# A change to a kernel

A Trainium2 kernel in Tile for eight cores. Each change is traced through the code before it is run; then its result is given, and at the end why.

## The inputs

The reference program's inputs, by name, type and shape, before any split over the cores:

~~~text
L0_attn_a_x: bfloat16 [8, 512, 256]
L0_attn_a_Win: bfloat16 [256, 512]
L0_attn_a_bin_: bfloat16 [512]
L0_attn_a_Bp: bfloat16 [512, 16]
L0_attn_a_Cp: bfloat16 [16, 512]
L0_attn_a_Dp: bfloat16 [512]
L0_attn_a_Wout: bfloat16 [512, 256]
L0_attn_a_bout: bfloat16 [256]
L0_attn_b_Wqkv: bfloat16 [768, 256]
L0_attn_b_Wout: bfloat16 [256, 256]
L0_ffn_router_w: bfloat16 [16, 256]
L0_ffn_bias: bfloat16 [16]
L0_ffn_gate_w: bfloat16 [16, 256, 256]
L0_ffn_up_w: bfloat16 [16, 256, 256]
L0_ffn_down_w: bfloat16 [16, 256, 256]
L0_ffn_sh_gate_w: bfloat16 [256, 512]
L0_ffn_sh_up_w: bfloat16 [256, 512]
L0_ffn_sh_down_w: bfloat16 [512, 256]
~~~

## The kernel

This version passes the check below.

~~~python
import ml_dtypes
import numpy as np
import concourse.bass as bass
import concourse.tile as tile
from concourse import mybir
from concourse.kernels.custom_comms.mesh import tile_mesh_allgather_device
F32 = mybir.dt.float32
BF16 = mybir.dt.bfloat16
I32 = mybir.dt.int32
ACT = mybir.ActivationFunctionType
ALU = mybir.AluOpType
AX = mybir.AxisListType
P = 128
NBLK = 4
D = 256
E = 16
H = 16
CAP = 64
def input_shard_spec():
    return {"L0_attn_a_x": (("core_a", "core_b", "hbm"), None, None)}
def kernel(tc, ins, outs):
    nc = tc.nc
    out = outs[0]
    from contextlib import ExitStack
    with ExitStack() as es:
        const = es.enter_context(tc.sbuf_pool(name="const", bufs=1))
        wts = es.enter_context(tc.sbuf_pool(name="wts", bufs=1))
        act = es.enter_context(tc.sbuf_pool(name="act", bufs=1))
        work = es.enter_context(tc.sbuf_pool(name="work", bufs=4))
        small = es.enter_context(tc.sbuf_pool(name="small", bufs=2))
        sp = es.enter_context(tc.sbuf_pool(name="sp", bufs=2))
        psU = es.enter_context(tc.psum_pool(name="psU", bufs=4))
        psB = es.enter_context(tc.psum_pool(name="psB", bufs=1))
        psC = es.enter_context(tc.psum_pool(name="psC", bufs=2))
        i = np.arange(P)
        ex = i[None, :] - i[:, None]
        tabs = [np.eye(P), ex >= 0, ex > 0]
        for dlt in range(4):
            n = ex + P * dlt
            tabs.append(np.where(n >= 0, 0.9 ** np.maximum(n, 0).astype(np.float64), 0.0))
        cbf_np = np.concatenate([t.astype(np.float64) for t in tabs], axis=1).astype(ml_dtypes.bfloat16)
        par = (i // 16) % 2
        beat_np = np.where(np.arange(4)[None, :] < np.arange(4)[:, None], -1e-37, 0.0).reshape(1, 16).repeat(P, 0)
        cf_np = np.concatenate(
            [
                np.tile(np.arange(1, P + 1), (P, 1)),
                np.stack([(par == 0) * 0.25, (par == 1) * 0.25], 1),
                beat_np,
            ],
            axis=1,
        ).astype(np.float32)
        cbf_d = nc.inline_tensor(cbf_np, name="cbf_tab")
        cf_d = nc.inline_tensor(cf_np, name="cf_tab")
        x0 = act.tile([P, NBLK, D], BF16, name="x0")
        xsrc = ins["L0_attn_a_x"][0].rearrange("(b p) d -> p b d", p=P)
        nc.sync.dma_start(out=x0[:, 0:2], in_=xsrc[:, 0:2])
        nc.sync.dma_start(out=x0[:, 2:4], in_=xsrc[:, 2:4])
        cbf = const.tile([P, 7 * P], BF16, name="cbf")
        identt = const.tile([P, P], BF16, name="identt")
        nc.scalar.dma_start(out=identt[:], in_=cbf_d[:, 0:P])
        win = wts.tile([P, 2, 512], BF16, name="win")
        nc.scalar.dma_start(out=win[:], in_=ins["L0_attn_a_Win"][:, :].rearrange("(p k) f -> p k f", k=2))
        wouta = wts.tile([P, 4, D], BF16, name="wouta")
        nc.scalar.dma_start(out=wouta[:], in_=ins["L0_attn_a_Wout"][:, :].rearrange("(p k) f -> p k f", k=4))
        nc.scalar.dma_start(out=cbf[:, P:], in_=cbf_d[:, P:])
        cf = const.tile([P, cf_np.shape[1]], F32, name="cf")
        nc.scalar.dma_start(out=cf[:], in_=cf_d[:])
        ident = identt[:]
        tri = cbf[:, P : 2 * P]
        ustr = cbf[:, 2 * P : 3 * P]
        decay = cbf[:, 3 * P :].rearrange("p (d t) -> p d t", t=P)
        iota1 = cf[:, 0:P]
        pm = cf[:, P : P + 2]
        beat = cf[:, P + 2 : P + 18].rearrange("p (i j) -> p i j", i=4)
        mhalf_t = const.tile([P, 2], F32, name="mhalf_t")
        nc.vector.memset(mhalf_t[:], -0.5)
        mhalf = mhalf_t[:]
        onesrow = const.tile([1, P], BF16, name="onesrow")
        nc.vector.memset(onesrow[:], 1.0)
        onescol = const.tile([P, 1], BF16, name="onescol")
        nc.vector.memset(onescol[:], 1.0)
        cp = wts.tile([16, 512], BF16, name="cp")
        nc.gpsimd.dma_start(out=cp[:], in_=ins["L0_attn_a_Cp"][:, :])
        bp = wts.tile([P, 4, 16], BF16, name="bp")
        nc.gpsimd.dma_start(out=bp[:], in_=ins["L0_attn_a_Bp"][:, :].rearrange("(p k) j -> p k j", k=4))
        bin_ = wts.tile([P, 4], BF16, name="bin_")
        nc.gpsimd.dma_start(out=bin_[:], in_=ins["L0_attn_a_bin_"][:].rearrange("(p k) -> p k", k=4))
        dp = wts.tile([P, 4], BF16, name="dp")
        nc.gpsimd.dma_start(out=dp[:], in_=ins["L0_attn_a_Dp"][:].rearrange("(p k) -> p k", k=4))
        bout = wts.tile([1, D], BF16, name="bout")
        rw = wts.tile([E, D], BF16, name="rw")
        biasb = wts.tile([P, E], BF16, name="biasb")
        shg = wts.tile([P, 2, 512], BF16, name="shg")
        shu = wts.tile([P, 2, 512], BF16, name="shu")
        shd = wts.tile([P, 4, D], BF16, name="shd")
        wq = wts.tile([P, 6, D], BF16, name="wq")
        wo = wts.tile([P, 2, D], BF16, name="wo")
        nc.sync.dma_start(out=wq[:], in_=ins["L0_attn_b_Wqkv"][:, :].rearrange("(m p) d -> p m d", p=P))
        nc.sync.dma_start(out=shg[:], in_=ins["L0_ffn_sh_gate_w"][:, :].rearrange("(p k) f -> p k f", k=2))
        nc.sync.dma_start(out=shu[:], in_=ins["L0_ffn_sh_up_w"][:, :].rearrange("(p k) f -> p k f", k=2))
        nc.sync.dma_start(out=shd[:], in_=ins["L0_ffn_sh_down_w"][:, :].rearrange("(p k) f -> p k f", k=4))
        gw, uw, dw = [], [], []
        for j in range(E // 2):
            for lst, nm in ((gw, "gate"), (uw, "up"), (dw, "down")):
                w_ = wts.tile([P, 2, 2, D], BF16, name=f"{nm}{j}")
                nc.sync.dma_start(
                    out=w_[:], in_=ins[f"L0_ffn_{nm}_w"][2 * j : 2 * j + 2].rearrange("e (p k) f -> p e k f", k=2)
                )
                lst += [w_[:, 0], w_[:, 1]]
        nc.sync.dma_start(out=wo[:], in_=ins["L0_attn_b_Wout"][:, :].rearrange("(m p) d -> p m d", p=P))
        def transpose_to(dst, src_list):
            n = len(src_list)
            w = src_list[0].shape[0]
            pt = psC.tile([P, n * w], BF16, name="pt", tag="m")
            for i, s in enumerate(src_list):
                nc.tensor.transpose(pt[:, i * w : (i + 1) * w], s, ident[:w, :w])
            nc.scalar.copy(dst, pt[:])
        def ln_scale(xin, hf, keep=False):
            st = small.tile([P, 2, 6], F32, name="st")
            mv = small.tile([P, 2, 2], F32, name="mv")
            rs = small.tile([P, 2], F32, name="rs")
            for i in range(2):
                nc.vector.bn_stats(out=st[:, i], in_=xin[:, 2 * hf + i])
            for i in range(2):
                nc.vector.bn_aggr(out=mv[:, i], in_=st[:, i])
            nc.vector.tensor_scalar(out=rs[:], in0=mv[:, :, 1], scalar1=1e-5, scalar2=None, op0=ALU.add)
            nc.gpsimd.tensor_tensor(out=rs[:], in0=rs[:], in1=mhalf, op=ALU.pow)
            return mv, rs
        def ln_apply(xin, xnb, xnT, hf, mv, rs, engines=None):
            for i in range(2):
                b = 2 * hf + i
                nc.vector.tensor_scalar(
                    out=xnb[:, b], in0=xin[:, b], scalar1=mv[:, i, 0:1], scalar2=rs[:, i : i + 1], op0=ALU.subtract, op1=ALU.mult
                )
            for i in range(2):
                b = 2 * hf + i
                pt = psC.tile([P, 2, P], BF16, name="pt", tag="m")
                for k in range(2):
                    nc.tensor.transpose(pt[:, k], xnb[:, b, k::2], ident)
                dst = xnT[:, :, b * P : (b + 1) * P]
                if i == 0:
                    nc.vector.tensor_copy(out=dst, in_=pt[:])
                else:
                    nc.scalar.copy(dst, pt[:])
        def layernorm_T(xin, xnb, xnT, hf):
            ln_apply(xin, xnb, xnT, hf, *ln_scale(xin, hf))
        def route(xnT, blocks, nm):
            nb = len(blocks)
            lg = psC.tile([P, nb, E], F32, name="lg", tag="m")
            for i, b in enumerate(blocks):
                for k in range(2):
                    nc.tensor.matmul(
                        lg[:, i], lhsT=xnT[:, k, b * P : (b + 1) * P], rhs=rwt[:, k], start=(i == 0 and k == 0), stop=(i == nb - 1 and k == 1)
                    )
            v = nc.vector
            t = lambda n, *s, dt=F32: small.tile([P, *s], dt, name=f"{n}_{nb}", bufs=1)
            ex = t("ex", nb, E)
            nc.scalar.activation(ex[:], lg[:], ACT.Exp, scale=-1.0)
            v.tensor_scalar(out=ex[:], in0=ex[:], scalar1=1.0, scalar2=None, op0=ALU.add)
            sc = t("sc", nb, E)
            v.reciprocal(sc[:], ex[:])
            s = t("s", 4 * nb, 6)
            bias4 = biasb[:].rearrange("p (g j) -> p g j", j=4).unsqueeze(1)
            v.tensor_tensor(
                out=s[:, :, 0:4].rearrange("p (b g) j -> p b g j", b=nb), in0=sc[:].rearrange("p b (g j) -> p b g j", j=4),
                in1=bias4.to_broadcast([P, nb, 4, 4]), op=ALU.add,
            )
            v.tensor_copy(out=s[:, :, 4:6], in_=s[:, :, 0:2])
            s4 = s[:, :, 0:4]
            pr = t("pr", 4 * nb, 2, 4)
            v.tensor_tensor(out=pr[:, :, 0], in0=s4, in1=s[:, :, 1:5], op=ALU.add)
            v.tensor_tensor(out=pr[:, :, 1], in0=s4, in1=s[:, :, 2:6], op=ALU.add)
            gs = t("gs", nb, 4)
            v.tensor_reduce(
                out=gs[:].rearrange("p b g -> p (b g)"), in_=pr[:].rearrange("p q a j -> p q (a j)"), axis=AX.X, op=ALU.max
            )
            df = t("df", nb, 4, 4)
            v.tensor_tensor(
                out=df[:], in0=gs[:].unsqueeze(2).to_broadcast([P, nb, 4, 4]),
                in1=gs[:].unsqueeze(3).to_broadcast([P, nb, 4, 4]), op=ALU.subtract,
            )
            v.tensor_tensor(out=df[:], in0=df[:], in1=beat.unsqueeze(1).to_broadcast([P, nb, 4, 4]), op=ALU.is_gt)
            rk = t("rk", 4 * nb)
            v.tensor_reduce(out=rk[:].rearrange("p (b g) -> p b g", b=nb), in_=df[:], axis=AX.X, op=ALU.add)
            gm = t("gm", 4 * nb, dt=I32)
            v.tensor_scalar(out=gm[:], in0=rk[:], scalar1=1.5, scalar2=None, op0=ALU.is_lt)
            mk = t("mk", nb, E)
            nc.gpsimd.memset(mk[:], -1.0)
            v.copy_predicated(
                mk[:].rearrange("p b (g j) -> p (b g) j", j=4), gm[:].unsqueeze(2).to_broadcast([P, 4 * nb, 4]), s4
            )
            m8 = t("m8", nb, 8)
            v8 = t("v8", nb, 8)
            nc.gpsimd.memset(v8[:], 3e38)
            for i in range(nb):
                v.max(out=m8[:, i], in_=mk[:, i])
            v.tensor_copy(out=v8[:, :, 0:4], in_=m8[:, :, 0:4])
            rp = t("rp", nb, 24)
            pad = t("pad", nb, 24)
            nc.gpsimd.memset(pad[:, :, E:], 3e38)
            v.tensor_copy(out=pad[:, :, 0:E], in_=mk[:])
            for i in range(nb):
                v.match_replace(out=rp[:, i], in_to_replace=v8[:, i], in_values=pad[:, i], imm_value=-3e38)
            sgb = t("sgb", nb, E, dt=BF16)
            v.tensor_tensor(out=sgb[:], in0=rp[:, :, 0:E], in1=mk[:], op=ALU.not_equal)
            pq = psC.tile([P, nb, E], F32, name="pq", tag="m")
            nc.tensor.matmul(pq[:].rearrange("p b e -> p (b e)"), lhsT=ustr, rhs=sgb[:].rearrange("p b e -> p (b e)"), start=True, stop=True)
            q = act.tile([P, nb, E], F32, name=f"q{nm}")
            v.scalar_tensor_tensor(out=q[:], in0=pq[:], scalar=1.0, in1=sgb[:], op0=ALU.add, op1=ALU.mult)
            tw = t("tw", nb, E)
            v.tensor_tensor(out=tw[:], in0=sgb[:], in1=sc[:], op=ALU.mult)
            den = t("den", nb, 1)
            v.tensor_reduce(out=den[:, :, 0], in_=tw[:], axis=AX.X, op=ALU.add)
            v.tensor_scalar(out=den[:], in0=den[:], scalar1=1e-20, scalar2=None, op0=ALU.add)
            rec = t("rec", nb, 1)
            v.reciprocal(rec[:], den[:])
            cw = act.tile([P, nb, E], F32, name=f"cw{nm}")
            v.scalar_tensor_tensor(out=cw[:], in0=tw[:], scalar=1.25, in1=rec[:].to_broadcast([P, nb, E]), op0=ALU.mult, op1=ALU.mult)
            return q, cw
        def dispatch(xnb, q, cw, rnd, hf):
            pmat = sp.tile([P, 2, E, CAP], BF16, name="pmat")
            pc = sp.tile([P, 2, E, CAP], BF16, name="pc")
            xg = sp.tile([P, 2, E, 2, CAP], BF16, name="xg")
            pct = sp.tile([P, 2, 8, P], BF16, name="pct")
            for g in range(2):
                es_ = slice(8 * g, 8 * g + 8)
                for i in range(2):
                    nc.vector.tensor_tensor(
                        out=pmat[:, i, es_], in0=iota1[:, rnd * CAP : (rnd + 1) * CAP].unsqueeze(1).to_broadcast([P, 8, CAP]),
                        in1=q[i][:, es_].unsqueeze(2).to_broadcast([P, 8, CAP]), op=ALU.is_equal,
                    )
                    nc.gpsimd.tensor_tensor(
                        out=pc[:, i, es_], in0=pmat[:, i, es_], in1=cw[i][:, es_].unsqueeze(2).to_broadcast([P, 8, CAP]), op=ALU.mult
                    )
                for i in range(2):
                    for k in range(2):
                        pg = psU.tile([P, 8, CAP], F32, name="pg", tag="up")
                        nc.tensor.matmul(
                            pg[:].rearrange("p e s -> p (e s)"), lhsT=xnb[:, 2 * hf + i, k::2],
                            rhs=pmat[:, i, es_].rearrange("p e s -> p (e s)"), start=True, stop=True,
                        )
                        dst = xg[:, k, es_, i]
                        if k == 0:
                            nc.scalar.copy(dst, pg[:])
                        else:
                            nc.vector.tensor_copy(out=dst, in_=pg[:])
            return pmat, pc, xg, pct
        def scatter_T(pc, pct, i):
            pt = psC.tile([P, 8, P], BF16, name="pt", tag="m")
            for j in range(8):
                nc.tensor.transpose(pt[:, j], pc[:, i, 2 * j : 2 * j + 2].rearrange("p e s -> p (e s)"), ident)
            nc.scalar.copy(pct[:, i], pt[:])
        def glu_tile(ps, hh, mode):
            g = ps[:, 0]
            sg_ = work.tile([P, D], BF16, name="sg_")
            if mode == "silu":
                nc.scalar.activation(sg_[:], g, ACT.Silu)
                nc.vector.scalar_tensor_tensor(out=hh, in0=sg_[:], scalar=2.0, in1=ps[:, 1], op0=ALU.mult, op1=ALU.mult)
                return
            th = work.tile([P, D], F32, name="th")
            nc.scalar.activation(th[:], g, ACT.Tanh, scale=0.5)
            if mode == "pool":
                gs_ = work.tile([P, D], BF16, name="gs_")
                nc.scalar.copy(gs_[:], g)
                nc.gpsimd.tensor_scalar(out=th[:], in0=th[:], scalar1=1.0, scalar2=None, op0=ALU.add)
                nc.gpsimd.tensor_tensor(out=sg_[:], in0=th[:], in1=gs_[:], op=ALU.mult)
            else:
                nc.vector.scalar_tensor_tensor(out=sg_[:], in0=th[:], scalar=1.0, in1=g, op0=ALU.add, op1=ALU.mult)
            nc.vector.tensor_tensor(out=hh, in0=sg_[:], in1=ps[:, 1], op=ALU.mult)
        def shared_up(xnT, hf, mode):
            tok = slice(hf * 256, hf * 256 + 256)
            hs = act.tile([P, 4, D], BF16, name="hsh", bufs=2)
            for f in range(4):
                ps = psU.tile([P, 2, D], F32, name="ps", tag="up")
                for w in range(2):
                    for k in range(2):
                        nc.tensor.matmul(
                            ps[:, w], lhsT=(shg, shu)[w][:, k, f::4], rhs=xnT[:, k, tok],
                            start=(w == 0 and k == 0), stop=(w == 1 and k == 1),
                        )
                glu_tile(ps, hs[:, f], mode)
            return hs
        def experts(xnb, q, cw, rnd, hf, hs, mode, finish):
            first = [True]
            pmat, pc, xg, pct = dispatch(xnb, q, cw, rnd, hf)
            yield
            acc = psB.tile([P, 2, D], F32, name="acc", tag="acc")
            def add_to_acc(i, lhsT, rhs, last=False):
                nc.tensor.matmul(acc[:, i], lhsT=lhsT, rhs=rhs, start=first[0], stop=last)
                first[0] = False
            if hs is not None:
                for f in range(4):
                    for i in range(2):
                        add_to_acc(i, hs[:, f, i * P : (i + 1) * P], shd[:, f])
            hh_, ys = {}, {}
            def up(j):
                hh = work.tile([P, 2, 2, 2 * CAP], BF16, name="hh")
                for a in range(2):
                    e = 2 * j + a
                    ps = psU.tile([P, 2, 2, 2 * CAP], F32, name="ps", tag="up")
                    for w in range(2):
                        for f in range(2):
                            for k in range(2):
                                nc.tensor.matmul(
                                    ps[:, w, f], lhsT=(gw, uw)[w][e][:, k, f::2], rhs=xg[:, k, e].rearrange("p b s -> p (b s)"),
                                    start=(w == 0 and f == 0 and k == 0), stop=(w == 1 and f == 1 and k == 1),
                                )
                    glu_tile(ps[:].rearrange("p w f t -> p w (f t)"), hh[:, a].rearrange("p f t -> p (f t)"), mode)
                hh_[j] = hh
            def down(j):
                hh = hh_[j]
                py = psC.tile([P, 2, D], F32, name="py", tag="m")
                for i in range(2):
                    for f in range(2):
                        for a in range(2):
                            nc.tensor.matmul(
                                py[a * CAP : (a + 1) * CAP, i], lhsT=hh[:, a, f, i * CAP : (i + 1) * CAP], rhs=dw[2 * j + a][:, f],
                                start=(i == 0 and f == 0), stop=(i == 1 and f == 1),
                            )
                yy = work.tile([P, 2, D], BF16, name="yy")
                nc.any.tensor_copy(out=yy[:], in_=py[:])
                ys[j] = yy
            def comb(j):
                for i in range(2):
                    add_to_acc(i, pct[:, i, j], ys[j][:, i], last=(j == 7 and i == 1))
            up(0)
            yield
            up(1)
            scatter_T(pc, pct, 0)
            yield
            down(0)
            scatter_T(pc, pct, 1)
            for j in range(2, 10):
                if j < 8:
                    up(j)
                yield
                if j - 1 < 8:
                    down(j - 1)
                comb(j - 2)
                yield
            finish(acc)
        xnb0 = act.tile([P, NBLK, D], BF16, name="xnb0", tag="xnb", bufs=3)
        xnT0 = act.tile([P, 2, 512], BF16, name="xnT0", tag="xnT", bufs=3)
        xiT = act.tile([P, 4, 512], BF16, name="xiT")
        zz = act.tile([P, NBLK, D], BF16, name="zz")
        x1 = act.tile([P, NBLK, D], F32, name="x1", tag="xf", bufs=2)
        xnb1 = act.tile([P, NBLK, D], BF16, name="xnbm1", tag="xnb", bufs=3)
        xnT1 = act.tile([P, 2, 512], BF16, name="xnTm1", tag="xnT", bufs=3)
        cpt = wts.tile([P, 4, 16], BF16, name="cpt")
        gi = wts.tile([P, 4], F32, name="gi")
        wg = wts.tile([P, 4, D], BF16, name="wg")
        wd = wts.tile([P, 4, D], BF16, name="wd")
        rwt = wts.tile([P, 2, E], BF16, name="rwt")
        def inner(hf):
            tok = slice(hf * 256, hf * 256 + 256)
            for c2 in range(2):
                ps = psU.tile([P, 2, D], F32, name="ps", tag="up")
                for c in range(2):
                    for k in range(2):
                        nc.tensor.matmul(ps[:, c], lhsT=win[:, k, 2 * c2 + c :: 4], rhs=xnT0[:, k, tok], start=(c == 0 and k == 0), stop=(c == 1 and k == 1))
                for c in range(2):
                    cc = 2 * c2 + c
                    nc.scalar.activation(xiT[:, cc, tok], ps[:, c], ACT.Silu, bias=bin_[:, cc : cc + 1])
        def decay_in(hf):
            pz = psU.tile([P, 2, D], F32, name="pz", tag="up")
            for i in range(2):
                b = 2 * hf + i
                for c in range(4):
                    nc.tensor.matmul(pz[:, i], lhsT=xiT[:, c, b * P : (b + 1) * P], rhs=wg[:, c], start=(i == 0 and c == 0), stop=(i == 1 and c == 3))
            nc.vector.tensor_copy(out=zz[:, 2 * hf : 2 * hf + 2], in_=pz[:])
        def decay_out(hf):
            pa = psB.tile([P, 2, D], F32, name="acc", tag="acc")
            for i in range(2):
                b = 2 * hf + i
                for c in range(4):
                    nc.tensor.matmul(pa[:, i], lhsT=xiT[:, c, b * P : (b + 1) * P], rhs=wd[:, c], start=(i == 0 and c == 0), stop=False)
                nc.tensor.matmul(pa[:, i], lhsT=onesrow[:], rhs=bout[:], start=False, stop=False)
            for i in range(2):
                b = 2 * hf + i
                for kb in range(b + 1):
                    nc.tensor.matmul(pa[:, i], lhsT=decay[:, b - kb], rhs=zz[:, kb], start=False, stop=(i == 1 and kb == b))
            nc.vector.tensor_tensor(out=x1[:, 2 * hf : 2 * hf + 2], in0=pa[:], in1=x0[:, 2 * hf : 2 * hf + 2], op=ALU.add)
        vv = act.tile([P, NBLK, H, 17], BF16, name="vv")
        EN = mybir.EngineType
        startup = tc.manual_schedule(engines={EN.PE, EN.DVE, EN.Activation, EN.Pool})
        startup.__enter__()
        l0 = ln_scale(x0, 0)
        l1 = ln_scale(x0, 1)
        nc.gpsimd.dma_start(out=bout[:], in_=ins["L0_attn_a_bout"][:].rearrange("(o d) -> o d", o=1))
        nc.gpsimd.dma_start(out=rw[:], in_=ins["L0_ffn_router_w"][:, :])
        nc.gpsimd.dma_start(
            out=biasb[:], in_=ins["L0_ffn_bias"][:].rearrange("(o d) -> o d", o=1).to_broadcast([P, E])
        )
        nc.gpsimd.memset(vv[:, :, :, 16:17], 1.0)
        ln_apply(x0, xnb0, xnT0, 0, *l0)
        inner(0)
        ln_apply(x0, xnb0, xnT0, 1, *l1)
        transpose_to(cpt[:].rearrange("p k j -> p (k j)"), [cp[:, k::4] for k in range(4)])
        gp = small.tile([P, 4, 16], F32, name="gp")
        nc.vector.tensor_tensor(out=gp[:], in0=bp[:], in1=cpt[:], op=ALU.mult)
        nc.vector.tensor_reduce(out=gi[:], in_=gp[:], axis=AX.X, op=ALU.add)
        for k in range(4):
            nc.vector.tensor_scalar(out=wg[:, k], in0=wouta[:, k], scalar1=gi[:, k : k + 1], scalar2=None, op0=ALU.mult)
        for k in range(4):
            nc.vector.tensor_scalar(out=wd[:, k], in0=wouta[:, k], scalar1=dp[:, k : k + 1], scalar2=None, op0=ALU.mult)
        inner(1)
        decay_in(0)
        transpose_to(rwt[:].rearrange("p k e -> p (k e)"), [rw[:, k::2] for k in range(2)])
        decay_out(0)
        decay_in(1)
        l0 = ln_scale(x1, 0)
        decay_out(1)
        ln_apply(x1, xnb1, xnT1, 0, *l0)
        l1 = ln_scale(x1, 1)
        nc.vector.tensor_scalar(out=shd[:], in0=shd[:], scalar1=0.5, scalar2=None, op0=ALU.mult)
        hs10 = shared_up(xnT1, 0, "silu")
        ln_apply(x1, xnb1, xnT1, 1, *l1)
        startup.__exit__(None, None, None)
        q1, c1 = route(xnT1, (0, 1, 2, 3), "m1")
        x2 = act.tile([P, NBLK, D], F32, name="x2", tag="xf", bufs=2)
        wqT = wts.tile([P, 2, 768], BF16, name="wqT")
        woT = wts.tile([P, 2, D], BF16, name="woT")
        def attn_weights():
            for m in range(6):
                pt = psC.tile([P, 2, P], BF16, name="pt", tag="m")
                for k in range(2):
                    nc.tensor.transpose(pt[:, k], wq[:, m, k::2], ident)
                nc.any.tensor_copy(out=wqT[:, :, m * P : (m + 1) * P], in_=pt[:])
            for m in range(2):
                pt = psC.tile([P, 2, P], BF16, name="pt", tag="m")
                for k in range(2):
                    nc.tensor.transpose(pt[:, k], wo[:, m, k * P : (k + 1) * P], ident)
                nc.any.tensor_copy(out=woT[:, :, m * P : (m + 1) * P], in_=pt[:])
        xnbb = act.tile([P, NBLK, D], BF16, name="xnbb", tag="xnb", bufs=3)
        xnTb = act.tile([P, 2, 512], BF16, name="xnTb", tag="xnT", bufs=3)
        kT = act.tile([P, 2, 512], BF16, name="kT")
        qT = act.tile([P, 2, 2, 512], BF16, name="qT")
        x3 = act.tile([P, NBLK, D], F32, name="x3", tag="xf", bufs=2)
        def qkv(hf):
            layernorm_T(x2, xnbb, xnTb, hf)
            tok = slice(hf * 256, hf * 256 + 256)
            for m in range(2):
                pq = psC.tile([P, 2, D], F32, name="pq", tag="m")
                for w in range(2):
                    for k in range(2):
                        nc.tensor.matmul(
                            pq[:, w], lhsT=wqT[:, k, w * 256 + m * P : w * 256 + (m + 1) * P], rhs=xnTb[:, k, tok],
                            start=(w == 0 and k == 0), stop=(w == 1 and k == 1),
                        )
                for par in range(2):
                    nc.vector.tensor_scalar(out=qT[:, par, m, tok], in0=pq[:, 0], scalar1=pm[:, par : par + 1], scalar2=None, op0=ALU.mult)
                nc.any.tensor_copy(out=kT[:, m, tok], in_=pq[:, 1])
            pv = psC.tile([P, 2, D], F32, name="pv", tag="m")
            for i in range(2):
                b = 2 * hf + i
                for k in range(2):
                    nc.tensor.matmul(
                        pv[:, i], lhsT=xnTb[:, k, b * P : (b + 1) * P], rhs=wqT[:, k, 512:768], start=(i == 0 and k == 0), stop=(i == 1 and k == 1)
                    )
            nc.any.tensor_copy(
                out=vv[:, 2 * hf : 2 * hf + 2, :, 0:16], in_=pv[:].rearrange("p b (h d) -> p b h d", h=H)
            )
        po_of, left = {}, {}
        def att_tiles(hf):
            for qb in (2 * hf, 2 * hf + 1):
                nk = qb + 1
                n = 4 // nk if nk < 3 else 1
                rows = [[h for h in range(H) if (h % 8) // 2 == r] for r in range(4)]
                for rr in (0, 2):
                    for c in range(0, 4, n):
                        yield qb, nk, n, [rows[rr][c : c + n], rows[rr + 1][c : c + n]]
        def att_scores(qb, nk, n, banks):
            qs = slice(qb * P, (qb + 1) * P)
            ps = [psU.tile([P, 512], F32, name="ps", tag="up") for _ in range(2)]
            w = n * nk * P
            for c in range(n):
                for kb in range(nk):
                    for j in range(2):
                        h = banks[j][c]
                        m, r, pr_ = h // 8, (h % 8) // 2 * 32, h % 2
                        o = (c * nk + kb) * P
                        nc.tensor.matmul(
                            ps[j][:, o : o + P], lhsT=kT[r : r + 32, m, kb * P : (kb + 1) * P], rhs=qT[r : r + 32, pr_, m, qs],
                            start=(c == 0 and kb == 0), stop=(c == n - 1 and kb == nk - 1),
                        )
            out_ = []
            for j in range(2):
                pp = work.tile([P, 512], BF16, name="pp", bufs=8)
                nc.scalar.activation(pp[:, :w], ps[j][:, :w], ACT.Exp)
                p4 = pp[:, :w].rearrange("p (c k q) -> p c k q", c=n, k=nk)
                dg = p4[:, :, nk - 1]
                nc.gpsimd.tensor_tensor(out=dg, in0=dg, in1=tri.unsqueeze(1).to_broadcast([P, n, P]), op=ALU.mult)
                out_.append(p4)
            return out_
        def att_av(qb, nk, n, banks, p4):
            if qb not in po_of:
                po_of[qb] = psB.tile([P, H, 17], F32, name="po", tag="po")
                left[qb] = H
            po = po_of[qb]
            for j in range(2):
                for c in range(n):
                    h = banks[j][c]
                    for kb in range(nk):
                        nc.tensor.matmul(
                            po[:, h], lhsT=p4[j][:, c, kb], rhs=vv[:, kb, h],
                            start=(left[qb] == H and kb == 0), stop=(left[qb] == 1 and kb == nk - 1),
                        )
                    left[qb] -= 1
            if left[qb]:
                return
            rc = small.tile([P, H, 1], F32, name="rc")
            nc.vector.reciprocal(rc[:], po[:, :, 16:17])
            on = work.tile([P, H, 16], BF16, name="on")
            nc.vector.tensor_tensor(out=on[:], in0=po[:, :, 0:16], in1=rc[:].to_broadcast([P, H, 16]), op=ALU.mult)
            onf = on[:].rearrange("p h d -> p (h d)")
            pt = psC.tile([P, 2, P], BF16, name="pt", tag="m")
            for k in range(2):
                nc.tensor.transpose(pt[:, k], onf[:, k * P : (k + 1) * P], ident)
            oT = work.tile([P, 2, P], BF16, name="oT")
            nc.any.tensor_copy(out=oT[:], in_=pt[:])
            pr = psC.tile([P, D], F32, name="pr", tag="m")
            for k in range(2):
                nc.tensor.matmul(pr[:], lhsT=oT[:, k], rhs=woT[:, k], start=(k == 0), stop=(k == 1))
            nc.vector.tensor_tensor(out=x3[:, qb], in0=pr[:], in1=x2[:, qb], op=ALU.add)
        def attention(hf):
            qkv(hf)
            yield
            pend = []
            for job in att_tiles(hf):
                pend.append((*job, att_scores(*job)))
                yield
                if len(pend) > 2:
                    att_av(*pend.pop(0))
            while pend:
                att_av(*pend.pop(0))
                yield
        def run(gen, n=10**6):
            for _ in range(n):
                if next(gen, "end") == "end":
                    return
        def mix(ga, gb, na, nb):
            while True:
                for _ in range(na):
                    if next(ga, "end") == "end":
                        return
                run(gb, nb)
        def finish1(hf):
            def f(acc):
                nc.vector.tensor_tensor(out=x2[:, 2 * hf : 2 * hf + 2], in0=acc[:], in1=x1[:, 2 * hf : 2 * hf + 2], op=ALU.add)
            return f
        def finish2(hf):
            def f(acc):
                y = act.tile([P, 2, D], BF16, name=f"y{hf}")
                nc.vector.tensor_tensor(out=y[:], in0=acc[:], in1=x3[:, 2 * hf : 2 * hf + 2], op=ALU.add)
                every = act.tile([P, 8, 2 * D], BF16, name=f"every{hf}")
                tile_mesh_allgather_device(
                    tc, every[:], y[:].rearrange("p b d -> p (b d)"), "R p f -> S p R f", replica_groups=[list(range(8))], stream=hf
                )
                for r in range(8):
                    nc.sync.dma_start(
                        out=out[r, hf * 256 : hf * 256 + 256, :].rearrange("(b p) d -> p b d", p=P),
                        in_=every[:, r].rearrange("p (b d) -> p b d", b=2),
                    )
            return f
        def halves(t, hf=None):
            return [t[:, i] for i in range(2)] if hf is None else [t[:, 2 * hf + i] for i in range(2)]
        attn_weights()
        hs11 = shared_up(xnT1, 1, "silu")
        run(experts(xnb1, halves(q1, 0), halves(c1, 0), 0, 0, hs10, "silu", finish1(0)))
        e11 = experts(xnb1, halves(q1, 1), halves(c1, 1), 0, 1, hs11, "tanh", finish1(1))
        run(e11, 3)
        b0 = attention(0)
        mix(e11, b0, 2, 1)
        b1 = attention(1)
        run(b1, 1)
        run(b0)
        xnb2 = act.tile([P, NBLK, D], BF16, name="xnbm2", tag="xnb", bufs=3)
        xnT2 = act.tile([P, 2, 512], BF16, name="xnTm2", tag="xnT", bufs=3)
        layernorm_T(x3, xnb2, xnT2, 0)
        q20, c20 = route(xnT2, (0, 1), "m20")
        run(b1, 5)
        hs20 = shared_up(xnT2, 0, "tanh")
        e20 = experts(xnb2, halves(q20), halves(c20), 0, 0, hs20, "tanh", finish2(0))
        mix(b1, e20, 2, 1)
        layernorm_T(x3, xnb2, xnT2, 1)
        run(e20, 1)
        q21, c21 = route(xnT2, (2, 3), "m21")
        run(e20)
        hs21 = shared_up(xnT2, 1, "silu")
        run(experts(xnb2, halves(q21), halves(c21), 0, 1, hs21, "silu", finish2(1)))
~~~

## The check

Each version is built for the chip and then run in the instruction-level simulator with its race detector on. The run must end, and the outputs must be finite and agree with the reference within bounds. A version can fail by a data race, a semaphore race, a deadlock, NaN or inf, wrong values, a read of memory that it has not written, or a refusal by the build. The simulator fills memory that was never written with NaN and refuses most reads of bytes that still belong to an earlier tile. Tile gives a tile its slot at its first write; tiles of one tag take their slots in the order in which the code first writes them, while other ready work may be reordered; a deadlock over slots is found when the kernel is built.

## Change 1, to the kernel above

~~~diff
--- before.py
+++ after.py
@@ -413,10 +413,10 @@
         ln_apply(x1, xnb1, xnT1, 0, *l0)
         l1 = ln_scale(x1, 1)
         nc.vector.tensor_scalar(out=shd[:], in0=shd[:], scalar1=0.5, scalar2=None, op0=ALU.mult)
-        hs10 = shared_up(xnT1, 0, "silu")
         ln_apply(x1, xnb1, xnT1, 1, *l1)
         startup.__exit__(None, None, None)
         q1, c1 = route(xnT1, (0, 1, 2, 3), "m1")
+        hs10 = shared_up(xnT1, 0, "silu")
         x2 = act.tile([P, NBLK, D], F32, name="x2", tag="xf", bufs=2)
         wqT = wts.tile([P, 2, 768], BF16, name="wqT")
         woT = wts.tile([P, 2, D], BF16, name="woT")
@@ -570,17 +570,18 @@
         e11 = experts(xnb1, halves(q1, 1), halves(c1, 1), 0, 1, hs11, "tanh", finish1(1))
         run(e11, 3)
         b0 = attention(0)
-        mix(e11, b0, 2, 1)
-        b1 = attention(1)
-        run(b1, 1)
-        run(b0)
+        mix(b0, e11, 1, 1)
         xnb2 = act.tile([P, NBLK, D], BF16, name="xnbm2", tag="xnb", bufs=3)
         xnT2 = act.tile([P, 2, 512], BF16, name="xnTm2", tag="xnT", bufs=3)
         layernorm_T(x3, xnb2, xnT2, 0)
+        run(e11, 1)
         q20, c20 = route(xnT2, (0, 1), "m20")
-        run(b1, 5)
+        run(e11)
+        b1 = attention(1)
+        run(b1, 1)
         hs20 = shared_up(xnT2, 0, "tanh")
         e20 = experts(xnb2, halves(q20), halves(c20), 0, 0, hs20, "tanh", finish2(0))
+        run(e20, 1)
         mix(b1, e20, 2, 1)
         layernorm_T(x3, xnb2, xnT2, 1)
         run(e20, 1)
~~~

### Trace

1. The hunks in order.
 - Hunk 1 moves `hs10 = shared_up(xnT1, 0, "silu")` past `startup.__exit__` and `route(xnT1, (0, 1, 2, 3), "m1")`. It touches tag "hsh" (2 slots), tag "up" in psU (4 banks), and `shg`, `shu`, `xnT1`.
 - Hunk 2a replaces `mix(e11, b0, 2, 1)` by `mix(b0, e11, 1, 1)`, and drops the `run(b0)` and early `b1` lines. It touches tags "m" (psC, 2 banks), "up", "acc", "po" and "xf".
 - Hunk 2b places `layernorm_T(x3, xnb2, xnT2, 0)`, `run(e11, 1)`, `route`, `run(e11)` in that order.
 - Hunk 2c starts `b1` after that, drops `run(b1, 5)`, and adds `run(e20, 1)` before `mix(b1, e20, 2, 1)`.

2. Hunk 1: does the moved call read anything not yet written? `xnT1` half 0 is written by `ln_apply(x1, xnb1, xnT1, 0, *l0)`, earlier. `hs10` is first read by the experts call far below. Tag "hsh" order stays hs10, hs11, hs20, hs21. "up" tiles are evacuated by `glu_tile` at once. Leaving the manual schedule only frees the ordering. Nothing fails here.

3. Step counts for `b0 = attention(0)`. Query block 0 has nk=1, n=4, giving 2 jobs; block 1 has nk=2, n=2, giving 4 jobs.
 - next 1 is `qkv(0)`; nexts 2, 3, 4 are scores 1, 2, 3.
 - next 5 is av 1 with scores 4; next 6 is av 2 with scores 5.
 - next 7 is av 3 with scores 6; next 8 is av 4 then av 5; next 9 is av 6; next 10 ends.
 Av 2 brings `left[0]` to 0 and writes `x3[:, 0]`; av 6 does the same for `x3[:, 1]`. The count for next 8 follows from `pend` holding jobs 4, 5, 6 on resumption.

4. Step counts for `e11`: yields 1 to 3 come from `run(e11, 3)`, then two per j for j = 2..9, 19 in all. The odd yields run `down(j - 1)`: down(1) at 5, down(2) at 7, down(3) at 9, down(4) at 11, down(5) at 13, down(6) at 15, down(7) at 17. `finish(acc)` follows yield 19.

5. Tag "xf" has `bufs=2` and three tiles: x1, x2, x3. x2 is still read by the same add that writes x3, `in0=pr[:], in1=x2[:, qb]`. So x3 must get x1's slot. The last reader of x1 is `finish1(1)`, `in1=x1[:, 2 * hf : 2 * hf + 2]`, run at the end of e11. The first write of x3 therefore cannot take a slot before e11 is complete.

6. Did the old order already meet this? Old `mix(e11, b0, 2, 1)` gave 8 rounds, so b0 reached next 8, and av 2 wrote `x3[:, 0]` in code before `finish1(1)`. One `pr` of tag "m" was parked in one of two banks, while later `py` tiles used the other. Av 6 and the layernorm of x3 came after `finish1(1)`. The remaining e11 work never needed x3, so it resolved.

7. New order: each round gives b0 one next and e11 one next. After 9 rounds e11 stands at yield 12, so down(1) to down(4) are written and down(5) to down(7) are not. Meanwhile av 2 and av 6 have each put a `pr` in tag "m". Both are read only by adds into x3, which wait for the slot. Both psC banks are then held.

8. Next in code, `layernorm_T(x3, xnb2, xnT2, 0)` transposes into `pt = psC.tile(..., tag="m")`, from data computed out of x3. Only afterwards come `run(e11, 1)` with down(5), and after `route`, `run(e11)` with down(6) and down(7), each taking `py` of tag "m". Tiles of one tag are first written in code order, so reordering cannot put those `py` tiles ahead of the parked ones.

9. The cycle closes: x3's slot needs x1's release; that needs `finish1(1)`; that needs `comb(5)` to `comb(7)` in `acc`; those need `py` of down(5) to down(7); those need "m" banks behind `pr` and the layernorm `pt`; these need x3. No line breaks it.

10. Remaining places. b1 has 19 yields; one goes to `run(b1, 1)`, then 9 rounds drive e20 from 1 to 10, and it finishes later by `run(e20)`. Tag "xnb" gives xnbm2 the slot of xnb0, dead since `route`'s predecessors, so that tag is free. "acc" passes from e11 to e20 in order. These close.

11. The cycle lies in slot allocation, is independent of timing, and would be met while the kernel is built, before any value is computed. The forecast is deadlock.

Verdict before the run: it deadlocks (chance of passing: 4 in 100).

### Result

The version deadlocked.

~~~text
concourse.bass_interp.DeadlockException: Deadlock detected!
Tile mk_2_2447 (needed by I-2448, InstMemset from kernel.py::188) is waiting for a slot of tag 'mk_2' (without tag= or offset=, a tile's tag is its name) of pool 'small' (bufs=1); all of that tag's slots are held by mk_2_1551.
Tile v8_2_2451 (needed by I-2452, InstMemset from kernel.py::194) is waiting for a slot of tag 'v8_2' (without tag= or offset=, a tile's tag is its name) of pool 'small' (bufs=1); all of that tag's slots are held by v8_2_1555.
Tile pad_2_2457 (needed by I-2458, InstMemset from kernel.py::200) is waiting for a slot of tag 'pad_2' (without tag= or offset=, a tile's tag is its name) of pool 'small' (bufs=1); all of that tag's slots are held by pad_2_1561.
Tile x3_512 (needed by I-1329, InstTensorTensor from kernel.py::524) is waiting for a slot of tag 'xf' of pool 'act' (bufs=2); all of that tag's slots are held by x1_213, x2_505.
If the tiles on a line above must be live at the same time, raise bufs= for their tag or give some of them another tag.
Core 0, ins I-1497, InstBNStats from kernel.py::123 deadlocked waiting for instruction I-1329, InstTensorTensor from kernel.py::524 to complete in instruction I-1497
Core 0, ins I-1498, InstBNStats from kernel.py::123 deadlocked waiting for instruction I-1462, InstTensorTensor from kernel.py::524 to complete in instruction I-1498
Core 0, ins I-1499, InstBNStatsAggregate from kernel.py::125 deadlocked waiting for instruction I-1497, InstBNStats from kernel.py::123 to complete in instruction I-1499
Core 0, ins I-1500, InstBNStatsAggregate from kernel.py::125 deadlocked waiting for instruction I-1498, InstBNStats from kernel.py::123 to complete in instruction I-1500
Core 0, ins I-1501, InstTensorScalarPtr from kernel.py::126 deadlocked waiting for instruction I-1500, InstBNStatsAggregate from kernel.py::125 to complete in instruction I-1501
[cut]
~~~

## Trying a fix

Steps 5, 7, 8 and 9 found it: `x3_512`, needed by I-1329 at line 524, waits for tag `xf`, held by `x1_213` and `x2_505`. A repair can give x3 a slot free before e11 ends; `xiT`'s equal-sized slot is dead after `decay_out(1)`.

~~~diff
--- before.py
+++ after.py
@@ -342,5 +342,5 @@
         xnb0 = act.tile([P, NBLK, D], BF16, name="xnb0", tag="xnb", bufs=3)
         xnT0 = act.tile([P, 2, 512], BF16, name="xnT0", tag="xnT", bufs=3)
-        xiT = act.tile([P, 4, 512], BF16, name="xiT")
+        xiT = act.tile([P, 4, 512], BF16, name="xiT", tag="xi")
         zz = act.tile([P, NBLK, D], BF16, name="zz")
         x1 = act.tile([P, NBLK, D], F32, name="x1", tag="xf", bufs=2)
@@ -436,5 +436,5 @@
         kT = act.tile([P, 2, 512], BF16, name="kT")
         qT = act.tile([P, 2, 2, 512], BF16, name="qT")
-        x3 = act.tile([P, NBLK, D], F32, name="x3", tag="xf", bufs=2)
+        x3 = act.tile([P, NBLK, D], F32, name="x3", tag="xi")
         def qkv(hf):
             layernorm_T(x2, xnbb, xnTb, hf)
~~~

Both tiles take 4096 bytes per partition, so the shared slot adds no SBUF, where a third xf slot would add 4096 bytes to a count near 207 of about 208 KiB. The x3 adds then need only `decay_out(1)` finished, so both `pr` banks drain before down(5). The `mk_2`, `v8_2` and `pad_2` waits should clear with route m20. A second cycle in the b1 and e20 interleave is the remaining risk; none appears in the tag orders. Chance of passing: 88 in 100.

The patched version passed the check.

The run confirms that giving x3 the slot of xiT removes the deadlock; the patched version was not run on a chip. The patch cures the fault for the check and keeps every reordering of the change. It adds no order: x3 depends on x1 half 1 through `route`, hence already on `decay_out(1)`. "need only `decay_out(1)` finished" holds for the slot alone; each add also reads `pr` and x2. The byte total near the limit was not tested.

## Why change 1 failed

The rule, from the check, is that tiles of one tag are first written in code order. Work that waits for an older tile's slot must therefore not hold all the PSUM banks of a tag of which the work up to the older tile's last reader still needs one, nor put ahead of that work, in the tag's order of first writes, one that itself waits. The printed part of the message names no psC tile; that link is read from the code.

The passing kernel also had two slots for three tiles. There `mix(e11, b0, 2, 1)` put only the first add before `finish1(1)`, leaving one psC bank free.

On a chip. The build stops while the instructions are being ordered, so no program exists and nothing reaches a chip.

The trace in hindsight. The forecast was right; steps 5 and 7 decided it. The counts hold against the code: 19 yields in step 4, with `down(1)` before yield 5; 8 rounds of the old mix in step 6; yield 12 with `down(5)` still unwritten in step 7; and `down(5)` in the `run(e11, 1)` of step 8. Step 6's "later `py` tiles" is one tile: in the old order only the `py` of `down(7)` comes after av 2. The result settles the xf cycle, and the patched version, which moves only xiT and x3 to a tag of their own, passed.

To carry over. When a change reorders interleaved generators, check for each tile that waits on an older tile's slot whether the work up to the older tile's last reader still needs slots, in PSUM or SBUF, of a tag whose slots the waiting work all holds, counting the `yield`s exactly.
